# A change to a kernel

A Trainium2 kernel in raw Bass. Each change is traced through the code before it is run; then its result is given, and at the end why.

## The inputs

The reference program's inputs, by name, type and shape:

~~~text
L0_attn_a_x: float32 [4, 1024, 128]
L0_attn_a_Wq: float32 [128, 128]
L0_attn_a_bq: float32 [128]
L0_attn_a_Wk: float32 [128, 128]
L0_attn_a_bk: float32 [128]
L0_attn_a_Wv: float32 [128, 128]
L0_attn_a_bv: float32 [128]
L0_attn_a_Wo: float32 [128, 128]
L0_attn_a_bo: float32 [128]
L0_attn_a_layerscale: float32 [128]
L0_attn_b_Wq: float32 [128, 1024]
L0_attn_b_Wk: float32 [128, 1024]
L0_attn_b_Wv: float32 [128, 1024]
L0_attn_b_Wo: float32 [1024, 128]
L0_ffn_ln_g: float32 [128]
L0_ffn_ln_b: float32 [128]
L0_ffn_router_w: float32 [128, 8]
L0_ffn_eg: float32 [8, 128]
L0_ffn_eb: float32 [8, 128]
L0_ffn_W1: float32 [8, 128, 512]
L0_ffn_b1: float32 [8, 512]
L0_ffn_W2: float32 [8, 128, 512]
L0_ffn_b2: float32 [8, 512]
L0_ffn_Wo: float32 [8, 512, 128]
L0_ffn_bo: float32 [8, 128]
~~~

## The kernel

This version passes the check below. Parts that the changes do not touch are left out, as marked.

~~~python
import math
from contextlib import ExitStack
import concourse.bass as bass
from concourse import mybir
F32 = mybir.dt.float32
F32R = mybir.dt.float32r
ALU = mybir.AluOpType
ACT = mybir.ActivationFunctionType
AX = mybir.AxisListType.X
P = 128
D = 128
BATCH = 4
SEQ = 1024
# ... lines 14 to 19 left out
        self.chain_sem = sem("dve_chain")
# ... lines 21 to 27 left out
    def link(self, ins):
        ins.then_inc(self.sem, 1)
        self.k += 1
        self.eng.wait_ge(self.sem, self.base + self.k)
# ... lines 32 to 44 left out
def sigmoid_attention(nc, X, ident, w, folded, zeros, sorter, blocks, choices, shared):
    with ExitStack() as ctx:
        sb = lambda name, shape, dt=F32: ctx.enter_context(nc.sbuf_tensor("a_" + name, shape, dt))
        bank = lambda name: ctx.enter_context(nc.psum_tensor("a_" + name, [P, HALF], F32))
        sem = lambda name: ctx.enter_context(nc.semaphore("a_" + name))
# ... lines 50 to 52 left out
        bo = sb("bo", [P, D])
# ... lines 54 to 60 left out
        hT = sb("hT", [P, SEQ])
# ... lines 62 to 78 left out
        turned = sem("turned")
# ... lines 80 to 91 left out
        with nc.allow_non_contiguous_dma("small vectors, once"), nc.Block() as block:
            @block.sync
            def _(sp):
# ... lines 95 to 101 left out
                sp.dma_start(bo[:], w["L0_attn_a_bo"].partition_broadcast(P)).then_inc(loaded, 16)
# ... lines 103 to 141 left out
            def _(pe):
                def turn_tokens(b):
                    pe.wait_ge(hn_ready, b + 1)
                    for g in range(2):
                        for j in range(4):
                            last = pe.transpose(ring[g][:, j * P:(j + 1) * P], hn[:, 4 * g + j, :], ident[:])
                        last.then_inc(turned, 1)
                def project(b, j):
# ... lines 150 to 153 left out
                    pe.matmul(ring[j % 2][:, 0:3 * D], hT[:, j * P:(j + 1) * P],
                              wT[:, 0:3, :].rearrange("p a e -> p (a e)"), start=True, stop=True).then_inc(qkv_made, 1)
                def turn_qk(b, g):
# ... lines 157 to 164 left out
                    last.then_inc(turned, 1)
# ... lines 166 to 257 left out
            def _(act):
# ... lines 259 to 264 left out
                def copy_tokens(b):
                    for g in range(2):
                        act.wait_ge(turned, 6 * b + g + 1)
                        act.activation(hT[:, g * HALF:(g + 1) * HALF], ring[g][:], ACT.Copy).then_inc(evac, 1)
                def copy_qk(b, g):
                    act.wait_ge(turned, 6 * b + 3 + g)
# ... lines 271 to 349 left out
            def _(dve):
# ... lines 351 to 381 left out
                def update_half(b, h):
                    dve.wait_ge(proj_done, 2 * b + h + 1)
                    wide = lambda t: t[:].unsqueeze(1).to_broadcast([P, 4, D])
                    Xh = X[:, b * TPB + 4 * h:b * TPB + 4 * h + 4, :]
                    chain.link(dve.tensor_tensor(upd[:, h], proj[h][:].rearrange("p (j e) -> p j e", e=D), wide(bo), ALU.add))
# ... lines 387 to 481 left out
HC = HIDDEN // P
ROWS = 256
BLOCKS = (2 * BATCH * SEQ - EXPERTS) // ROWS + EXPERTS
MOST = BATCH * SEQ // ROWS
# ... lines 486 to 491 left out
class ExpertWeights:
    def __init__(self, nc):
        dram = lambda name, shape: nc.dram_tensor(name, shape, F32, kind="Internal").ap()
        self.weights = dram("f_weights", [EXPERTS * P, WIDE])
        self.sorted_rows = [dram(f"f_sorted{i}", [PLACES * ROWS, WITH_ID]) for i in range(2)]
        self.outputs = dram("f_outputs", [PAIRED, D])
class Zeros:
    DEEP = 3
# ... lines 500 to 504 left out
class Clear:
    PIECES = PLACES * ROWS // (P * Zeros.DEEP)
# ... lines 507 to 517 left out
class Fold:
# ... lines 519 to 559 left out
    def pool(self, pool, first, end):
        pool.wait_ge(self.vec_loaded, self.VECTORS)
        for e in range(first, end):
# ... lines 563 to 565 left out
            pool.tensor_tensor(self.wg[e % 2][:], self.wbuf[e % 2][:],
                               self.eg[:, e:e + 1].unsqueeze(2).to_broadcast([P, 2, HIDDEN]), ALU.mult).then_inc(self.scaled, 1)
# ... lines 568 to 590 left out
        self.both = sb(name + "_both", [P, rows, 2])
# ... lines 592 to 622 left out
        self.parts, self.both = sized("parts", [P, TPB, 6]), sized("both", [P, TPB, 2])
# ... lines 624 to 635 left out
class Sorter:
    E8 = EXPERTS
    N_CONSTS = 7
    def __init__(self, sb, sem, X, ident, w):
# ... lines 640 to 642 left out
        names = ("loaded", "consts", "measured", "rooted", "biased", "normal", "scaled", "xf_ready", "turned", "xfT_ready",
                 "routed", "logits_taken", "picked_ready", "counted", "counts_taken", "slots_ready", "z_ready", "z_copied", "numbered")
        (self.loaded, self.consts, self.measured, self.rooted, self.biased, self.normal, self.scaled, self.xf_ready, self.turned,
# ... lines 646 to 653 left out
        self.before, self.ones = sb("before", [P, P]), sb("ones", [P, P])
# ... lines 655 to 666 left out
        earlier = [(layer, u) for layer in range(self.layer + 1) for u in range(len(UNITS)) if (layer, u) <= (self.layer, n)]
# ... lines 668 to 707 left out
    def pool_gain(self, pool, n):
# ... lines 709 to 712 left out
        pool.tensor_tensor(self.data(n), self.normal_rows(n), self.gain[:].unsqueeze(1).to_broadcast([P, self.tiles(n), D]),
                           ALU.mult).then_inc(self.scaled, 1)
    def pool_shift(self, pool, n):
        pool.wait_ge(self.scaled, self.pooled(n) + 1)
        pool.tensor_tensor(self.data(n), self.data(n), self.shift[:].unsqueeze(1).to_broadcast([P, self.tiles(n), D]),
                           ALU.add).then_inc(self.xf_ready, 1)
    def vector_gain(self, dve, chain, n):
# ... lines 720 to 722 left out
        spread = lambda v: v[:].unsqueeze(1).to_broadcast([P, self.tiles(n), D])
# ... lines 724 to 759 left out
        last = {BUFFERS[self.layer][n]: n for n in range(len(UNITS))}
# ... lines 761 to 763 left out
    def turn(self, pe, n, half, bank):
# ... lines 765 to 771 left out
        last.then_inc(self.turned, 1)
# ... lines 773 to 788 left out
    def copy_turned(self, act, n, half, bank):
        xfT = self.arrays[n].xfT
        act.wait_ge(self.turned, self.halves(n) + half + 1)
# ... lines 792 to 806 left out
    def hat_free(self, eng, n):
        users = [u for u in range(n) if HATS[self.layer][u] == HATS[self.layer][n]]
        if users:
            eng.wait_ge(self.turned, self.halves(users[-1] + 1))
# ... lines 811 to 832 left out
    def scalar_z(self, act, n, half):
        a = self.arrays[n]
        if half == 0:
            act.wait_ge(self.biased, 2 * self.number(n) + 2)
            if self.hats[n] is None:
                act.wait_ge(self.turned, self.halves(n) + 2)
# ... lines 839 to 866 left out
        gain, add = (1.0, EPS) if which else (1.0 + EPS, EPS * EPS)
# ... lines 868 to 887 left out
    def spread(self, v, T):
        return v.unsqueeze(2).to_broadcast([P, T, self.E8])
# ... lines 890 to 897 left out
    def first_best(self, dve, chain, n):
        a, T = self.arrays[n], self.tiles(n)
        order = self.rev[:].unsqueeze(1).to_broadcast([P, T, self.E8])
# ... lines 901 to 930 left out
    def tiles_before(self, dve, chain, n):
# ... lines 932 to 935 left out
        self.place_made = chain.mark(dve.tensor_tensor(self.place[n + 1][:].unsqueeze(2), self.place[n][:].unsqueeze(2),
                                                       a.prefix[:, :, TPB - 1:TPB], ALU.add))
    def places(self, dve, chain, n):
# ... lines 939 to 941 left out
        chain.link(dve.tensor_tensor(mine, mine, self.place[n][:].unsqueeze(2).to_broadcast([P, self.E8, T]), ALU.add))
        chain.link(dve.tensor_tensor(a.within[:, 0:T], a.within[:, 0:T], mine.rearrange("p e n -> p n e"), ALU.add))
        both = a.picked[:, 0:2, 0:T]
        chain.link(dve.tensor_tensor(both, both, a.within[:, 0:T].unsqueeze(1).to_broadcast([P, 2, T, self.E8]), ALU.mult))
# ... lines 946 to 955 left out
class BlockTable:
# ... lines 957 to 966 left out
    def pool_consts(self, pool):
        imprecise = dict(base=0, channel_multiplier=0, allow_small_or_imprecise_dtypes=True)
        pool.iota(self.counts_to, pattern=[[0, EXPERTS], [ROWS, MOST]], **imprecise).then_inc(self.consts, 1)
# ... lines 970 to 975 left out
    def vector(self, dve, chain):
        E8, top, gates, blocks = EXPERTS, self.sorter.top, self.gates, self.blocks
        link, tt, ts = chain.link, dve.tensor_tensor, dve.tensor_scalar
# ... lines 979 to 982 left out
        link(tt(self.cmp3, self.total.unsqueeze(2).to_broadcast([P, E8, MOST]), self.counts_to, ALU.is_gt))
# ... lines 984 to 986 left out
        end = self.block_end[:, 0:E8 - 1].unsqueeze(1).to_broadcast(most)
        link(tt(self.ended, end, self.block_no.unsqueeze(2).to_broadcast(most), ALU.is_le))
# ... lines 989 to 1001 left out
class BesideSlots:
# ... lines 1003 to 1030 left out
    def pool_rest(self, pool, turned):
        s = self.sorter
        pool.wait_ge(turned, 8 * (self.END - 2))
# ... lines 1034 to 1054 left out
        s, bank = self.sorter, self.banks[0]
# ... lines 1056 to 1100 left out
    def vector(self, dve, chain, sl, wo_taken):
        s, (n, t) = self.sorter, self.when(sl)
        if t in (0, 1):
            if t == 0:
                dve.wait_ge(wo_taken, self.EVERY * (n + 1))
            s.statistics(dve, chain, n, 0, t)
        if t == 2:
            s.aggregate(dve, chain, n)
        if t == 3:
            s.variance(dve, chain, n, 0)
        if t == 5:
            s.inverse(dve, chain, n, 0)
        if t == 6:
            s.correct(dve, chain, n)
        if t in (12, 13):
            s.statistics(dve, chain, n, 1, t - 12)
        if t == 14:
            s.take_logits(dve, n, 0, self.misc)
            s.aggregate(dve, chain, n)
        if t == 15:
            s.variance(dve, chain, n, 1)
        if t == 17:
            s.inverse(dve, chain, n, 1)
            s.correct(dve, chain, n)
        if t == 18:
            s.take_logits(dve, n, 1, self.misc)
        if t == 19:
            s.best_of(dve, chain, n)
        if t == 20:
            s.first_best(dve, chain, n)
            s.pick_first(dve, chain, n)
        if t == 21:
            s.second_of(dve, chain, n)
            s.first_best(dve, chain, n)
            s.pick_second(dve, chain, n)
        if t == 22:
            s.take_counts(dve, n, self.misc)
        if t == 23:
            s.tiles_before(dve, chain, n)
        if t == 24:
            s.places(dve, chain, n)
        if t == 25:
            s.to_slots(dve, chain, n)
    def measure_tokens(self, dve, chain, n, wo_taken, times):
        s = self.sorter
        dve.wait_ge(wo_taken, times)
        s.statistics(dve, chain, n, 0, 0)
        s.aggregate(dve, chain, n)
        s.variance(dve, chain, n, 0)
    def normal_tokens(self, dve, chain, n):
        s = self.sorter
        s.inverse(dve, chain, n, 0)
        s.correct(dve, chain, n)
        s.vector_rows(dve, n)
        s.vector_gain(dve, chain, n)
        s.statistics(dve, chain, n, 1, 0)
        s.aggregate(dve, chain, n)
        s.variance(dve, chain, n, 1)
    def choose(self, dve, chain, n, bank):
        s = self.sorter
        s.inverse(dve, chain, n, 1)
        s.correct(dve, chain, n)
        s.take_logits(dve, n, 0, bank)
        s.pick(dve, chain, n)
    def vector_end(self, dve, chain, sl, k, wo_taken):
        if sl == self.END + 1 and k == 3:
            self.measure_tokens(dve, chain, 3, wo_taken, self.END - 2)
        if sl == self.END + 2 and k == 0:
            self.normal_tokens(dve, chain, 3)
        if sl == self.END + 3 and k == 0:
            self.choose(dve, chain, 3, self.banks[0][0])
    def vector_rest(self, dve, chain, wo_taken):
        s = self.sorter
        self.measure_tokens(dve, chain, 4, wo_taken, self.END)
        s.find_slots(dve, chain, 3, self.banks[0][1])
        self.normal_tokens(dve, chain, 4)
        self.choose(dve, chain, 4, self.banks[1][0])
        s.find_slots(dve, chain, 4, self.banks[1][1])
        self.table.vector(dve, chain)
class ExpertSems:
    DEEP = 3
    def __init__(self, sem):
        self.steps = [sem("e_" + n) for n in ("turned", "zT_ready", "x2_done", "up_done", "x2_ready", "act_ready", "x1_taken",
                                              "front_ready", "back_ready", "down_done", "y_ready")]
        self.loads = [[sem(f"e_{n}{i}") for i in range(self.DEEP)] for n in ("w_loaded", "bo_loaded", "z_loaded")]
def run_experts(nc, ident, w, folded, sorted_rows, blocks, shared, sems, run, tag):
    QB = ROWS // P
    DEEP = ExpertSems.DEEP
    with ExitStack() as ctx:
        sb = lambda name, shape, dt=F32: ctx.enter_context(nc.sbuf_tensor(tag + name, shape, dt))
        bank = lambda name: ctx.enter_context(nc.psum_tensor(tag + name, [P, HALF], F32))
        sem = lambda name: ctx.enter_context(nc.semaphore(tag + name))
        many = lambda name, n, shape: [sb(f"{name}{i}", shape) for i in range(n)]
        weights = many("w", DEEP, [P, WIDE])
        bo = many("bo", DEEP, [P, D])
        z = many("z", DEEP, [P, QB, WITH_ID])
        dest = sb("dest", [P, BLOCKS, QB], mybir.dt.uint32)
        zT = many("zT", DEEP, [P, ROWS])
        hT = many("hT", DEEP, [P, HC, ROWS])
        y = many("y", DEEP, [P, QB, D])
        x2 = many("x2", 2, [P, ROWS])
        act2 = many("act2", 2, [P, ROWS])
        hid = many("hid", 2, [P, 2, ROWS])
        p1, p2 = ([bank(f"{n}{i}") for i in range(DEEP)] for n in ("p1", "p2"))
        turn, py = bank("turn"), bank("py")
        turned, zT_ready, x2_done, up_done, x2_ready, act_ready, x1_taken, front_ready, back_ready, down_done, y_ready = sems.steps
        w_loaded, bo_loaded, z_loaded = sems.loads
        stored = [sem(f"stored{i}") for i in range(DEEP)]
# ... lines 1209 to 1214 stand in the diff
        def every(step):
            for t in range(BLOCKS):
                step(t // DEEP, t, t % DEEP)
        view = sorted_rows.rearrange("(t q p) d -> t p q d", q=QB, p=P)
        with nc.Block() as block:
            @block.sync
            def _(sp):
                def expert(t):
                    return sp.value_load(blocks[0:1, 0, bass.ds(t, 1)], min_val=0, max_val=EXPERTS - 1)
                def place(t):
                    return sp.value_load(blocks[0:1, 1, bass.ds(t, 1)], min_val=0, max_val=PLACES - 1)
                def rows(at):
                    return view[bass.ds(at, 1), :, :, :].rearrange("a p q d -> (a p) q d")
                def load_weights(i, e):
                    sp.dma_start(weights[i][:], folded.weights[bass.ds(e * P, P), :]).then_inc(w_loaded[i], 16)
                def load_rows(i, at):
                    sp.dma_start(z[i][:], rows(at)).then_inc(z_loaded[i], 16)
                def load_bias(i, e):
                    sp.dma_start(bo[i][:], w["L0_ffn_bo"][bass.ds(e, 1), :].rearrange("a d -> (a d)").partition_broadcast(P)).then_inc(bo_loaded[i], 16)
                def step(j, t, i):
                    nxt, ahead = (i + 1) % DEEP, (i + 2) % DEEP
                    e = expert(t + 1) if t + 1 < BLOCKS else None
                    at = place(t + 2) if t + 2 < BLOCKS else None
                    if t + 1 < BLOCKS:
                        if t >= 2:
                            sp.wait_ge(down_done, blocks_before + t - 1)
                        load_weights(nxt, e)
                    if t + 2 < BLOCKS:
                        if t >= 1:
                            sp.wait_ge(turned, blocks_before + t)
                        if t >= 2:
                            sp.wait_ge(y_ready, blocks_before + t - 1)
                        elif t == 1:
                            sp.wait_ge(x1_taken, chunks_before + 2)
                        load_rows(ahead, at)
                    if t + 1 < BLOCKS:
                        if t + 2 >= BLOCKS:
                            sp.wait_ge(y_ready, blocks_before + t - 1)
                        load_bias(nxt, e)
                e, at = expert(0), [place(i) for i in range(2)]
                load_rows(0, at[0])
                load_weights(0, e)
                load_rows(1, at[1])
                load_bias(0, e)
                every(step)
                for i in range(DEEP):
                    sp.wait_ge(w_loaded[i], loads_before + 16 * ROUNDS)
                    sp.wait_ge(z_loaded[i], loads_before + 16 * ROUNDS)
                    sp.wait_ge(bo_loaded[i], loads_before + 16 * ROUNDS)
            @block.tensor
            def _(pe):
                def up(t, i, c):
                    n, deep = HC * t + c, (HC * i + c) % DEEP
                    if n >= DEEP:
                        pe.wait_ge(x1_taken, chunks_before + n - DEEP + 1)
                    pe.matmul(p2[deep][:, 0:ROWS], up_w(i, 1, c), zT[i][:], start=True, stop=True).then_inc(x2_done, 1)
                    pe.matmul(p1[deep][:, 0:ROWS], up_w(i, 0, c), zT[i][:], start=True, stop=True).then_inc(up_done, 1)
                def down(t, i, q):
# ... lines 1273 to 1282 stand in the diff
                def turn_rows(j, t, i):
                    pe.wait_ge(z_loaded[i], loads_before + 16 * (j + 1))
                    if t >= 1:
                        pe.wait_ge(zT_ready, blocks_before + t)
                    for q in range(QB):
                        last = pe.transpose(turn[:, q * P:(q + 1) * P], z[i][:, q, 0:D], ident[:])
                    last.then_inc(turned, 1)
                def step(j, t, i):
                    pe.wait_ge(w_loaded[i], loads_before + 16 * (j + 1))
                    pe.wait_ge(zT_ready, blocks_before + t + 1)
                    up(t, i, 0)
                    if t + 1 < BLOCKS:
                        turn_rows(j + (i + 1) // DEEP, t + 1, (i + 1) % DEEP)
                    up(t, i, 1)
                    up(t, i, 2)
                    up(t, i, 3)
                    for q in range(QB):
                        if t >= 1:
                            down(t - 1, (i - 1) % DEEP, q)
                turn_rows(0, 0, 0)
                every(step)
                for q in range(QB):
                    down(BLOCKS - 1, (BLOCKS - 1) % DEEP, q)
            @block.scalar
            def _(act):
                def tokens(t, i):
                    act.wait_ge(turned, blocks_before + t + 1)
                    act.activation(zT[i][:], turn[:, 0:ROWS], ACT.Copy).then_inc(zT_ready, 1)
                def step(j, t, i):
                    for c in range(HC):
                        act.wait_ge(x2_ready, chunks_before + HC * t + c + 1)
                        act.activation(act2[c % 2][:], x2[c % 2][:], ACT.Silu, bias=bias(i, 1, c)).then_inc(act_ready, 1)
                        if c == 0 and t + 1 < BLOCKS:
                            tokens(t + 1, (i + 1) % DEEP)
                tokens(0, 0)
                every(step)
            @block.gpsimd
            def _(pool):
                def store(t):
                    pool.wait_ge(y_ready, blocks_before + t + 1)
                    for q in range(QB):
                        pool.indirect_dma_start(out=folded.outputs, out_offset=bass.IndirectOffsetOnAxis(ap=dest[:, t, q:q + 1], axis=0),
                                                in_=y[t % DEEP][:, q, :], in_offset=None, bounds_check=PAIRED - 1,
                                                oob_is_err=False).then_inc(stored[t % DEEP], 16)
                for t in range(BLOCKS):
                    pool.wait_ge(x1_taken, chunks_before + HC * t + 2)
                    if t >= DEEP:
                        pool.wait_ge(down_done, blocks_before + t - DEEP + 1)
                    pool.tensor_scalar(hT[t % DEEP][:, 0:2, :], hid[0][:], CLAMP, -CLAMP, ALU.min, ALU.max).then_inc(front_ready, 1)
                    if t >= 2:
                        store(t - 2)
                for t in (BLOCKS - 2, BLOCKS - 1):
                    store(t)
                for i in range(DEEP):
                    pool.wait_ge(stored[i], 16 * QB * ROUNDS)
            @block.vector
            def _(dve):
                chain = Chain(dve, shared)
                def finish(j, t, i):
                    dve.wait_ge(down_done, blocks_before + t + 1)
# ... lines 1343 to 1349 stand in the diff
                    dve.wait_ge(z_loaded[i], loads_before + 16 * (j + 1))
                    dve.tensor_scalar(dest[:, t, :], z[i][:, :, D], float(PAIRED), None, ALU.add)
                def clip_x2(j, t, i, c):
                    if c == 0:
                        dve.wait_ge(w_loaded[i], loads_before + 16 * (j + 1))
                    dve.wait_ge(x2_done, chunks_before + HC * t + c + 1)
                    dve.tensor_scalar(x2[c % 2][:], p2[(HC * i + c) % DEEP][:, 0:ROWS], bias(i, 2, c), bias(i, 3, c),
                                      ALU.max, ALU.min).then_inc(x2_ready, 1)
                def product(t, i, c):
                    if c == 0 and t >= 1:
                        dve.wait_ge(front_ready, blocks_before + t)
                    dve.wait_ge(act_ready, chunks_before + HC * t + c + 1)
                    dve.wait_ge(up_done, chunks_before + HC * t + c + 1)
                    dve.scalar_tensor_tensor(hid[c // 2][:, c % 2, :], p1[(HC * i + c) % DEEP][:, 0:ROWS], bias(i, 0, c), act2[c % 2][:],
                                             ALU.add, ALU.mult).then_inc(x1_taken, 1)
                def clamp_back(t, i):
                    dve.wait_ge(x1_taken, chunks_before + HC * t + HC)
                    if t >= DEEP:
                        dve.wait_ge(down_done, blocks_before + t - DEEP + 1)
# ... lines 1369 to 1379 stand in the diff
                            finish(j - (1 if i < 2 else 0), t - 2, (i - 2) % DEEP)
                        if c == HC - 1:
                            clamp_back(t, i)
                clip_x2(0, 0, 0, 0)
                every(step)
                for t in (BLOCKS - 2, BLOCKS - 1):
                    finish(t // DEEP, t, t % DEEP)
                chain.close()
class Combine:
    def __init__(self, sb, sem, choices, folded):
        self.y = [sb(f"y{b}", [P, TPB, 2, D]) for b in range(BATCH)]
        self.loaded = [sem(f"loaded{b}") for b in range(BATCH)]
        self.scaled, self.added = sem("scaled"), sem("added")
        self.choices = choices
        self.rows = folded.outputs.rearrange("(n p k) d -> p n k d", p=P, k=2)
    def sync(self, sp):
        for b in range(BATCH):
            sp.dma_start(self.y[b][:], self.rows[:, b * TPB:(b + 1) * TPB, :, :]).then_inc(self.loaded[b], 16)
    def scalar_second(self, act, b):
        act.wait_ge(self.loaded[b], 16)
        for t in range(TPB):
            last = act.activation(self.y[b][:, t, 1, :], self.y[b][:, t, 1, :], ACT.Copy,
                                  scale=self.choices.gates[:, 1, b * TPB + t:b * TPB + t + 1])
        last.then_inc(self.scaled, 1)
    def vector_both(self, dve, X, b):
        dve.wait_ge(self.loaded[b], 16)
        for t in range(TPB):
            n = b * TPB + t
            last = dve.scalar_tensor_tensor(X[:, n, :], self.y[b][:, t, 0, :], self.choices.gates[:, 0, n:n + 1], X[:, n, :],
                                            ALU.mult, ALU.add)
        last.then_inc(self.added, 1)
        dve.wait_ge(self.scaled, b + 1)
        dve.wait_ge(self.added, 2 * b + 1)
        Xb = X[:, b * TPB:(b + 1) * TPB, :]
        dve.tensor_tensor(Xb, Xb, self.y[b][:, :, 1, :], ALU.add).then_inc(self.added, 1)
def combine_and_store(nc, X, choices, folded, out):
    with ExitStack() as ctx:
        sb = lambda name, shape, dt=F32: ctx.enter_context(nc.sbuf_tensor("c_" + name, shape, dt))
        sem = lambda name: ctx.enter_context(nc.semaphore("c_" + name))
        combine = Combine(sb, sem, choices, folded)
        stored = sem("stored")
        with nc.Block() as block:
            @block.scalar
            def _(act):
                for b in range(BATCH):
                    combine.scalar_second(act, b)
            @block.vector
            def _(dve):
                for b in range(BATCH):
                    combine.vector_both(dve, X, b)
            @block.sync
            def _(sp):
                combine.sync(sp)
                for b in range(BATCH):
                    sp.wait_ge(combine.added, 2 * (b + 1))
                    sp.dma_start(out[b].rearrange("(n p) d -> p n d", p=P), X[:, b * TPB:(b + 1) * TPB, :]).then_inc(stored, 16)
                sp.wait_ge(stored, 16 * BATCH)
HEADS = 16
HD = 64
KV_BLOCK = 64
NB = SEQ // KV_BLOCK
PAIRS = BATCH * HEADS // 2
QT = 2
GT = 2 * QT
GPP = TPB // QT
LAG = 3
BIG = 3.0e38
LEAST = 2.0e-38
CLEAR_IN = 12
PLACE_AT = 0
class Front:
    def __init__(self, sb, sem, X, ident, choices, folded, prob, first_hT, banks, hT_dram):
        self.X, self.ident, self.choices, self.prob, self.first_hT, self.banks, self.hT_dram = X, ident, choices, prob, first_hT, banks, hT_dram
        self.rows = folded.outputs.rearrange("(n p k) d -> p n k d", p=P, k=2)
        self.norm = [RowNorm(sb, f"h_norm{i}") for i in range(2)]
        self.loaded = [sem(f"h_loaded{b}") for b in range(BATCH)]
        self.scaled, self.added, self.var_ready, self.std_ready, self.hn_ready, self.turned, self.copied, self.stored = (
            sem("h_" + n) for n in ("scaled", "added", "var_ready", "std_ready", "hn_ready", "turned", "copied", "stored"))
    def tokens(self, n, i):
        return self.prob[n][i][:].rearrange("p (t d) -> p t d", d=D)
    def y(self, n, k):
        return self.tokens(n, k)
    def hn(self, n):
        return self.tokens(n, 2)
    def hT(self, n):
# ... lines 1465 to 1477 left out
    def copies(self, act, n):
        for g in range(2):
            act.wait_ge(self.turned, 2 * n + g + 1)
            act.activation(self.hT(n)[:, g * HALF:(g + 1) * HALF], self.banks[g][:], ACT.Copy).then_inc(self.copied, 1)
# ... lines 1482 to 1502 left out
    def tensor(self, pe, n):
# ... lines 1504 to 1506 left out
        for g in range(2):
            for t in range(4):
                last = pe.transpose(self.banks[g][:, t * P:(t + 1) * P], self.hn(n)[:, 4 * g + t, :], self.ident[:])
            last.then_inc(self.turned, 1)
    def store(self, pool, n):
# ... lines 1512 to 1514 left out
        pool.dma_start(self.hT_dram[:, n * SEQ:(n + 1) * SEQ], self.hT(n)[:]).then_inc(self.stored, 16)
def block_softmax_attention(nc, X, ident, w, choices, folded, zeros, sorter, blocks, shared):
    hT_dram = nc.dram_tensor("b_hT", [D, BATCH * SEQ], F32, kind="Internal").ap()
    with ExitStack() as ctx:
        sb = lambda name, shape, dt=F32: ctx.enter_context(nc.sbuf_tensor("b_" + name, shape, dt))
        psum = lambda name, cols: ctx.enter_context(nc.psum_tensor("b_" + name, [P, cols], F32))
        sem = lambda name: ctx.enter_context(nc.semaphore("b_" + name))
# ... lines 1522 to 1552 left out
        names = ("loaded", "scored", "max_ready", "prob_ready", "sum_ready", "gap_ready", "fall_ready",
                 "weight_ready", "scaled", "turned", "evac", "pv_done", "o_ready", "wo_done", "wo_taken",
                 "qk_made", "high_ready", "qk_taken", "q_dealt", "k_dealt", "v_made", "v_taken")
        s = {n: sem(n) for n in names}
        (loaded, scored, max_ready, prob_ready, sum_ready, gap_ready, fall_ready,
         weight_ready, scaled, turned, evac, pv_done, o_ready, wo_done, wo_taken,
# ... lines 1559 to 1602 left out
        with nc.Block() as block:
# ... lines 1604 to 1656 left out
            def _(pe):
# ... lines 1658 to 1690 left out
                def slot(j, r, scores, finish):
# ... lines 1692 to 1694 left out
                    for k in range(GT):
# ... lines 1696 to 1708 left out
                        if finish:
# ... lines 1710 to 1713 left out
                            for h in range(2):
# ... lines 1715 to 1721 left out
                                last.then_inc(turned, 1)
# ... lines 1723 to 1758 left out
            def _(act):
# ... lines 1760 to 1773 left out
                def slot(j, r, scores, finish):
# ... lines 1775 to 1777 left out
                    for k in range(GT):
# ... lines 1779 to 1781 left out
                        if finish:
                            for h in range(2):
                                act.wait_ge(turned, 8 * g + 2 * k + h + 1)
# ... lines 1785 to 1795 left out
                        if scores:
                            act.wait_ge(max_ready, 4 * sl + k + 1)
                            if k == 0 and sl >= 4:
                                act.wait_ge(turned, 8 * (sl - 3))
# ... lines 1800 to 1828 left out
            def _(dve):
# ... lines 1830 to 1834 left out
                def slot(j, r, scores, finish):
# ... lines 1836 to 1841 left out
                    for k in range(GT):
# ... lines 1843 to 1852 left out
                        if k == 0 and rest:
# ... lines 1854 to 1857 left out
                            dve.tensor_tensor(run_max[:], run_max[:], neg_m[nr % 2][:].unsqueeze(2).to_broadcast([P, GT, NB]), ALU.add).then_inc(gap_ready, 1)
# ... lines 1859 to 1900 left out
            def _(pool):
# ... lines 1902 to 1906 left out
                def weigh(n, r, k):
                    pool.wait_ge(weight_ready, n + 1)
                    tile = prob[r % 4][k][:].rearrange("p (n c) -> p n c", c=KV_BLOCK)
                    pool.tensor_tensor(tile, tile, weight[r % 2][:, k, :].unsqueeze(2).to_broadcast([P, NB, KV_BLOCK]),
                                       ALU.mult).then_inc(scaled, 1)
                def slot(j, r, scores, finish):
# ... lines 1913 to 1932 left out
                late.pool_rest(pool, turned)
def program(nc, w, out):
    with ExitStack() as ctx:
# ... lines 1936 to 1941 left out
        sorter = Sorter(lambda name, shape, dt=F32: ctx.enter_context(nc.sbuf_tensor("l_" + name, shape, dt)),
                        lambda name: ctx.enter_context(nc.semaphore("l_" + name)), X, ident, w)
        sems = ExpertSems(lambda name: ctx.enter_context(nc.semaphore(name)))
        with ExitStack() as first:
# ... lines 1946 to 1957 left out
            run_experts(nc, ident, w, folded, folded.sorted_rows[0], blocks, shared, sems, 0, "f1_e_")
        blocks = ctx.enter_context(nc.sbuf_tensor("l1_blocks", [P, 2, BLOCKS], mybir.dt.int32))
        block_softmax_attention(nc, X, ident, w, choices, folded, zeros, sorter, blocks, shared)
        run_experts(nc, ident, w, folded, folded.sorted_rows[1], blocks, shared, sems, 1, "f2_e_")
# ... lines 1962 to 1979 left out
~~~

## The check

Each version is built for the chip and then run in the instruction-level simulator with its race detector on. The run must end, and the outputs must be finite and agree with the reference within bounds. A version can fail by a data race, a semaphore race, a deadlock, NaN or inf, wrong values, a read of memory that it has not written, or a refusal by the build. The simulator fills memory that was never written with NaN and refuses most reads of bytes that still belong to an earlier tile. The race detector takes semaphore waits and drains, with what follows from them, as order. Queue order serves between TensorE's matmuls and transposes, except in the row-tile case below; on another engine it does not order a compute instruction's write after an earlier compute instruction's read, whatever the distance. It also counts as data races, when nothing orders them, two engines on one PSUM bank and 32-partition quadrant, reads included; two matmuls from different row tiles of one tiling mode into one bank and quadrant; and two Pool instructions in which different Q7 cores both read or both write the same 16 partitions, the cores being counted from each operand's start partition. A wait on an engine's compute instruction covers its earlier compute instructions. Most reads of SBUF or PSUM bytes last written under another tensor's name are refused, padding included.

## Change 1, to the kernel above

~~~diff
--- before.py
+++ after.py
@@ -1209,6 +1209,7 @@
         blocks_before, chunks_before, loads_before = run * BLOCKS, run * HC * BLOCKS, run * 16 * (BLOCKS // DEEP)
         up_w = lambda i, a, c: weights[i][:, UP + a * HIDDEN + c * P:UP + a * HIDDEN + (c + 1) * P]
         bias = lambda i, a, c: weights[i][:, BIAS + a * HC + c:BIAS + a * HC + c + 1]
+        down_bank = lambda t: py[:, (t % 2) * ROWS:(t % 2 + 1) * ROWS]
         down_w = lambda i, c: weights[i][:, DOWN + c * D:DOWN + (c + 1) * D]
         assert BLOCKS % DEEP == 0
         ROUNDS = BLOCKS // DEEP
@@ -1273,10 +1274,10 @@
                     if q == 0:
                         pe.wait_ge(front_ready, blocks_before + t + 1)
                         pe.wait_ge(back_ready, blocks_before + t + 1)
-                        if t >= 1:
-                            pe.wait_ge(y_ready, blocks_before + t)
+                        if t >= 2:
+                            pe.wait_ge(y_ready, blocks_before + t - 1)
                     for c in range(HC):
-                        last = pe.matmul(py[:, q * D:(q + 1) * D], hT[i][:, c, q * P:(q + 1) * P], down_w(i, c),
+                        last = pe.matmul(down_bank(t)[:, q * D:(q + 1) * D], hT[i][:, c, q * P:(q + 1) * P], down_w(i, c),
                                          start=c == 0, stop=c == HC - 1)
                     if q == QB - 1:
                         last.then_inc(down_done, 1)
@@ -1343,7 +1344,7 @@
                     dve.wait_ge(bo_loaded[i], loads_before + 16 * (j + 1))
                     if t >= DEEP:
                         dve.wait_ge(stored[i], 16 * QB * j)
-                    chain.link(dve.tensor_tensor(y[i][:], py[:, 0:ROWS].rearrange("p (q d) -> p q d", d=D),
+                    chain.link(dve.tensor_tensor(y[i][:], down_bank(t).rearrange("p (q d) -> p q d", d=D),
                                                  bo[i][:].unsqueeze(1).to_broadcast([P, QB, D]), ALU.add))
                     dve.tensor_scalar(y[i][:], y[i][:], CLAMP, -CLAMP, ALU.min, ALU.max).then_inc(y_ready, 1)
                 def places(j, t, i):
@@ -1369,11 +1370,14 @@
                     dve.tensor_scalar(hT[i][:, 2:HC, :], hid[1][:], CLAMP, -CLAMP, ALU.min, ALU.max).then_inc(back_ready, 1)
                 def step(j, t, i):
                     for c in range(HC):
+                        if c == 0:
+                            product(t, i, c)
                         if c < HC - 1:
                             clip_x2(j, t, i, c + 1)
                         elif t < BLOCKS - 1:
                             clip_x2(j + (i + 1) // DEEP, t + 1, (i + 1) % DEEP, 0)
-                        product(t, i, c)
+                        if c:
+                            product(t, i, c)
                         if c == 0:
                             places(j, t, i)
                         if c == 0 and t >= 2:
~~~

### Trace

1. Hunks in order.
- Hunk 1 adds `down_bank(t)`, the columns `(t % 2) * ROWS` to `(t % 2 + 1) * ROWS` of `py`. `py` is the single tensor made by `bank("py")`.
- Hunk 2 relaxes the PE wait in `down` from `y_ready >= blocks_before + t` (for t >= 1) to `blocks_before + t - 1` (for t >= 2), and writes `down_bank(t)`.
- Hunk 3 makes `finish` on Vector read `down_bank(t)`.
- Hunk 4 moves `product(t, i, 0)` ahead of `clip_x2(j, t, i, 1)`; chunks 1 to 3 keep their order.

2. Geometry. `bank` allocates `[P, HALF]` in F32, and `HALF` tokens match four 128-column transposes, so 512 columns, or 2048 bytes per partition. `ROWS = 256`, so even blocks use bytes 0 to 1023 and odd blocks bytes 1024 to 2047. The slice with q in 0..1 and D = 128 stays inside its 256 columns, and the rearranged read is [128, 2, 128]. Shapes are legal and nothing runs out of bounds. Both halves lie in the same 2 KiB bank; despite the name `down_bank`, there are not two banks.

3. Does the accumulation survive sharing? Each q group runs c = 0..3 in sequence on PE, with `start=c == 0`. A start clears the bank's written bits, not its data, as the Trainium skill's PSUM page says. No group is open when another begins, because all matmuls are on one queue in program order. The finished half of the other block keeps its data. Values are therefore not lost by the clearing.

4. Does hunk 4 deadlock? `product(t, i, 0)` needs `act_ready >= 4t+1`, `up_done >= 4t+1`, and for t >= 1 `front_ready >= t`. Silu for chunk 4t needs `x2_ready >= 4t+1`, given by `clip_x2` of chunk 0 issued in step t-1 (or before the loop for t = 0). `up(t, i, 0)` needs `x1_taken >= 4t-2`, that is product (t-1, 1), already issued. Pool's `front_ready` number t needs `x1_taken >= 4(t-1)+2`, also earlier, and for later blocks `down_done` of block t-1-DEEP. None of these needs `clip_x2` of chunk 4t+1, so there is no cycle.

5. Do the moved reads still find loaded weights and safe buffers? `bias(i, 0, 0)` is covered by the `w_loaded` wait in the earlier `clip_x2` of chunk 0. `clip_x2` of chunk 1 writes `x2[1]`, last read by Silu of the preceding block's chunk 3; product (t-1, 3) waited on that `act_ready`. `hid[0]` is protected by the `front_ready` wait, which still precedes the write in the same function. SP's `x1_taken >= 2` at t = 1 means product (0, 1), and `places(0)` still precedes that product, so the reload of z slot 0 is still covered.

6. Now the central question: may PE run `down(t)` while Vector reads for `finish(t-1)`? Old code forbade it: `pe.wait_ge(y_ready, blocks_before + t)` meant `finish(t-1)` had completed. The new value t-1 means only `finish(t-2)`. For t = 1 there is no `y_ready` wait at all.

7. First trips, run 0. PE calls `down(0)` at the end of step 1 and `down(1)` at the end of step 2. Vector calls `finish(0)` in step 2 at c = 0, after `product(2, 2, 0)`, `clip_x2` of chunk 1 and `places`. `down(1)` writes columns 256 to 511 of `py`; `finish(0)` reads columns 0 to 255, on all 128 partitions. Bytes are disjoint, but bank and all four quadrants are the same.

8. Could another wait order `finish(0)` before `down(1)`?
- `back_ready >= 2` is `clamp_back(1)`, issued in Vector step 1, before `finish(0)`.
- `front_ready >= 2` is Pool block 1, needing `x1_taken >= 6`, product (1, 1): earlier too.
- `up(2, 2, 3)` has n = 11 and waits `x1_taken >= 9`, which is product (2, 0). Vector issues that before `finish(0)`. Under hunk 4 it also precedes `clip_x2` of chunk 1.
- `turn_rows` for block 3 waits `zT_ready >= 3` and a load whose SP waits are `turned >= 1` and `x1_taken >= 2`. None reaches `finish(0)`.
- `w_loaded` for block 2 was issued by SP in its step 1, without a `y_ready` wait.
Through `x2_ready`, the matmuls wait on nothing later either: Silu (2, 0) depends on a clip done in step 1. No line closes it in this direction.

9. The opposite direction: `finish(0)` waits `down_done >= 1`, which covers only `down(0)`. `down(1)` is later in PE order and is not covered. The two accesses are unordered both ways.

10. A middle trip, t = 10: `down(10)` waits `y_ready >= 9` (`finish(8)`) and `up` of chunk 43+4 = n 47 waits `x1_taken >= 45`, product (11, 0). `finish(9)` is in Vector step 11 after that product, so the gap repeats.

11. The tail: PE issues `down(B-2)` in its last step, signals `down_done`, then begins `down(B-1)`, which needs `y_ready >= B-2` (`finish(B-3)`) and `back_ready >= B` (`clamp_back(B-1)`). Vector issues `finish(B-2)` only after `clamp_back(B-1)`. Here both are released close together, so a real overlap is likely.

12. Is overlap legal with disjoint columns? The Trainium skill's PSUM page says that TensorE writing and VectorE reading one bank × quadrant collide even at disjoint columns. The check counts that pair as a data race.

13. Other users of the relaxed wait. `y[i]` is still guarded by `stored[i]`; `hT` by `down_done`; SP's `load_rows` and `load_bias` hold their own `y_ready` waits. In-half reuse is sound: `down(t)` rewrites the half read by `finish(t-2)`, covered by `y_ready >= t-1`. No semaphore gains a second incrementer.

14. Weighing: deadlock, uninitialised reads and wrong sums closed above. What remains is the unordered PE write and Vector read in the one `py` bank, first at `down(1)` against `finish(0)`. The ordering is missing on every schedule, so the expected first failure is a data race by PSUM bank conflict.

Verdict before the run: it fails with a data race (chance of passing: 4 in 100).

### Result

The version failed with a data race.

~~~text
PsumBankConflict: PSUM bank conflict (core 0): PE WRITE(f1_e_py) and the earlier DVE READ(f1_e_py) both use PSUM bank 7, partitions 0-31, and nothing orders them: the earlier instruction is DVE instruction #791 and engine PE is only synchronized with DVE instructions through #788.
Prior Instruction I-6167 : DVE TensorTensor wait:S[e_bo_loaded0]>=16 out=[dt.float32@f1_e_y0_set:[[256, 128], [1, 256]]] in=[dt.float32@f1_e_py_set:[[512, 128], [1, 256]], dt.float32@f1_e_bo0_set:[[128, 128], [0, 2], [1, 128]]] op=AluOpType.add  update:S[dve_chain]++1
Current Instruction I-4258 :  PE Matmult wait:S[e_back_ready]>=2 out=[dt.float32@f1_e_py_set+256:[[512, 128], [1, 128]]] in=[dt.float32@f1_e_w1_set+1040:[[1552, 128], [1, 128]], dt.float32@f1_e_hT1_set:[[1024, 128], [1, 128]]] start_tensor_calc=True stop_tensor_calc=False tile_size=(128, 128) tile_position=(0, 0) 
~~~

## Why change 1 failed

Another version passed the same check. Against the failing version (the hunks that bear on the fault; one other is left out):

~~~diff
--- before.py
+++ after.py
@@ -1181,7 +1181,7 @@
     DEEP = 3
     def __init__(self, sem):
         self.steps = [sem("e_" + n) for n in ("turned", "zT_ready", "x2_done", "up_done", "x2_ready", "act_ready", "x1_taken",
-                                              "front_ready", "back_ready", "down_done", "y_ready")]
+                                              "front_ready", "back_ready", "down_done", "y_ready", "py_taken")]
         self.loads = [[sem(f"e_{n}{i}") for i in range(self.DEEP)] for n in ("w_loaded", "bo_loaded", "z_loaded")]
 def run_experts(nc, ident, w, folded, sorted_rows, blocks, shared, sems, run, tag):
     QB = ROWS // P
@@ -1203,13 +1203,12 @@
         hid = many("hid", 2, [P, 2, ROWS])
         p1, p2 = ([bank(f"{n}{i}") for i in range(DEEP)] for n in ("p1", "p2"))
         turn, py = bank("turn"), bank("py")
-        turned, zT_ready, x2_done, up_done, x2_ready, act_ready, x1_taken, front_ready, back_ready, down_done, y_ready = sems.steps
+        turned, zT_ready, x2_done, up_done, x2_ready, act_ready, x1_taken, front_ready, back_ready, down_done, y_ready, py_taken = sems.steps
         w_loaded, bo_loaded, z_loaded = sems.loads
         stored = [sem(f"stored{i}") for i in range(DEEP)]
         blocks_before, chunks_before, loads_before = run * BLOCKS, run * HC * BLOCKS, run * 16 * (BLOCKS // DEEP)
         up_w = lambda i, a, c: weights[i][:, UP + a * HIDDEN + c * P:UP + a * HIDDEN + (c + 1) * P]
         bias = lambda i, a, c: weights[i][:, BIAS + a * HC + c:BIAS + a * HC + c + 1]
-        down_bank = lambda t: py[:, (t % 2) * ROWS:(t % 2 + 1) * ROWS]
         down_w = lambda i, c: weights[i][:, DOWN + c * D:DOWN + (c + 1) * D]
         assert BLOCKS % DEEP == 0
         ROUNDS = BLOCKS // DEEP
@@ -1274,10 +1273,10 @@
                     if q == 0:
                         pe.wait_ge(front_ready, blocks_before + t + 1)
                         pe.wait_ge(back_ready, blocks_before + t + 1)
-                        if t >= 2:
-                            pe.wait_ge(y_ready, blocks_before + t - 1)
+                        if t >= 1:
+                            pe.wait_ge(py_taken, blocks_before + t)
                     for c in range(HC):
-                        last = pe.matmul(down_bank(t)[:, q * D:(q + 1) * D], hT[i][:, c, q * P:(q + 1) * P], down_w(i, c),
+                        last = pe.matmul(py[:, q * D:(q + 1) * D], hT[i][:, c, q * P:(q + 1) * P], down_w(i, c),
                                          start=c == 0, stop=c == HC - 1)
                     if q == QB - 1:
                         last.then_inc(down_done, 1)
@@ -1344,8 +1343,9 @@
                     dve.wait_ge(bo_loaded[i], loads_before + 16 * (j + 1))
                     if t >= DEEP:
                         dve.wait_ge(stored[i], 16 * QB * j)
-                    chain.link(dve.tensor_tensor(y[i][:], down_bank(t).rearrange("p (q d) -> p q d", d=D),
-                                                 bo[i][:].unsqueeze(1).to_broadcast([P, QB, D]), ALU.add))
+                    dve.tensor_tensor(y[i][:], py[:, 0:ROWS].rearrange("p (q d) -> p q d", d=D),
+                                      bo[i][:].unsqueeze(1).to_broadcast([P, QB, D]), ALU.add).then_inc(py_taken, 1)
+                    dve.wait_ge(py_taken, blocks_before + t + 1)
                     dve.tensor_scalar(y[i][:], y[i][:], CLAMP, -CLAMP, ALU.min, ALU.max).then_inc(y_ready, 1)
                 def places(j, t, i):
                     dve.wait_ge(z_loaded[i], loads_before + 16 * (j + 1))
~~~

The rule comes from the PSUM skill page, the stated check and the message: TensorE writing and VectorE reading one bank and quadrant must be ordered, even at disjoint columns. `py` is one tensor, 512 fp32 columns per partition in the message, hence one 2 KiB bank. `down_bank` splits its columns, not its bank.

In the first kernel `pe.wait_ge(y_ready, blocks_before + t)` held `down(t)` until `finish(t-1)` was done. The change waits for `t - 1`, and not at all at t = 1. So `down(1)`, I-4258 writing at `+256`, is unordered with the `py` read of `finish(0)`, I-6167, DVE #791. PE knows DVE only through #788. That is likely `product(2, 2, 0)`, learnt through `x1_taken >= 9`; `clip_x2`, `places` and then the read follow it.

The repair is a cure. `.then_inc(py_taken, 1)` sits on the reading instruction and `pe.wait_ge(py_taken, blocks_before + t)` orders each `down(t)` after it, while no longer waiting for the clamp. `down_bank` goes. `dve.wait_ge(py_taken, blocks_before + t + 1)` replaces the chain link before the clamp.

A chip is exposed too: the page measured PSUM_COLLISION on trn2 in 20 of 20 executes with such accesses made to overlap, and mostly wrong data in the colliding reads. Whether they overlap in this kernel is not run.

The trace in hindsight. Steps 6 to 8 decided it: the relaxed count, the pair `down(1)` and `finish(0)`, and the search for another ordering path. Recounted: n = 4·2+3 = 11, 11−3+1 = 9, the ninth product, (2, 0); for t = 10, 47−3+1 = 45, product (11, 0). The `x1_taken >= 9` bound fits #788, with three DVE instructions up to #791.

The result settles that the checker counts disjoint columns of one bank, and that no hidden path orders the pair. It leaves untested the deadlock reasoning of step 4 for this version; whether the passing version keeps the moved `product` is not shown, since one hunk of its diff is left out. Step 11's "a real overlap is likely" is a timing guess, not run.

To carry over. When a PSUM tensor is split into column halves for double buffering and a wait is relaxed by one trip, check whether the halves share a 2 KiB bank. If they do, the other engine's read of one half must still be ordered, before or after, with the matmul into the other.
